# A change to a kernel

A Trainium2 kernel in raw Bass. Each change is traced through the code before it is run; then its result is given, and at the end why.

## The inputs

The reference program's inputs, by name, type and shape:

~~~text
L0_attn_hidden_state: float32 [8, 256, 128]
L0_attn_attention_mask: int32 [4, 256]
L0_attn_w_q: float32 [128, 128]
L0_attn_w_k: float32 [128, 128]
L0_attn_w_v: float32 [128, 128]
L0_attn_w_o: float32 [128, 128]
L0_ffn_ln1_g: float32 [128]
L0_ffn_ln1_b: float32 [128]
L0_ffn_attn_w: float32 [128, 128]
L0_ffn_ln2_g: float32 [128]
L0_ffn_ln2_b: float32 [128]
L0_ffn_gate_w: float32 [8, 128]
L0_ffn_gate_proj: float32 [8, 512, 128]
L0_ffn_up_proj: float32 [8, 512, 128]
L0_ffn_down_proj: float32 [8, 128, 512]
~~~

## The kernel

This version passes the check below. Parts that the changes do not touch are left out, as marked.

~~~python
from contextlib import ExitStack
import concourse.bass as bass
from concourse import mybir
P = 128
F32 = mybir.dt.float32
BF16 = mybir.dt.bfloat16
U32 = mybir.dt.uint32
I32 = mybir.dt.int32
ALU = mybir.AluOpType
ACT = mybir.ActivationFunctionType
AX = mybir.AxisListType
EPS = 1e-5
HEADS = 16
HD = 8
# ... lines 15 to 17 left out
EXPERTS = 8
TOP = 2
LAG = 2
RING = 4
ROW = 132
C_IDENT, C_UPPER, C_ONES, C_IOTA, C_REGION, C_DEST = 0, 128, 256, 384, 400, 416
C_LOWER, C_STEP, C_TILE, C_PAD, C_SHARE, C_END = 424, 488, 504, 544, 676, 684
class Batch:
    def __init__(self, n, parity, pair):
        self.n, self.parity, self.pair = n, parity, pair
    def plus(self, d):
        p = self.parity + d
        return Batch(self.n + d, p % 2, self.pair + p // 2)
def fixed(n):
    return Batch(n, n % 2, n // 2)
class Tile:
    def __init__(self, n, slot, round_):
        self.n, self.slot, self.parity, self.round = n, slot, slot % 2, round_
    def plus(self, d):
        s = self.slot + d
        return Tile(self.n + d, s % RING, self.round + s // RING)
def fixed_tile(n):
    return Tile(n, n % RING, n // RING)
def block_kernel(nc, x, wqk, wv, wo, attn_w, gate_w, norms, gate_up, down, consts, out):
    NB, S, D = x.shape
    QT = S // P
    NT = NB * QT
    TOKENS = NB * S
    INTER = down.shape[1] // EXPERTS
    IC = INTER // P
    REGION = TOKENS + P
# ... lines 49 to 54 left out
    xs = nc.dram_tensor("routed_rows", [EXPERTS * REGION + P, ROW], F32, kind="Internal").ap()
# ... lines 56 to 58 left out
    with ctx:
        def sb(name, shape, dt=F32):
            return ctx.enter_context(nc.sbuf_tensor(name, shape, dt))
        def bank(name):
            return ctx.enter_context(nc.psum_tensor(name, [P, 512], F32))
        def sem(name):
            return ctx.enter_context(nc.semaphore(name))
        cst = sb("cst", [P, C_END])
        ident = cst[:, C_IDENT:C_IDENT + P]
        iota8 = cst[:, C_IOTA:C_IOTA + 16].rearrange("p (t e) -> p t e", e=EXPERTS)
        region_base = cst[:, C_REGION:C_REGION + 16]
        ident_b = sb("ident_b", [P, P], BF16)
# ... lines 71 to 76 stand in the diff
        wqk_sb = sb("wqk_sb", [P, 2, P])
        wv_sb = sb("wv_sb", [P, P])
        wo_sb = sb("wo_sb", [P, P])
        attn_w_sb = sb("attn_w_sb", [P, P])
        gate_w_sb = sb("gate_w_sb", [P, EXPERTS])
        norms_sb = sb("norms_sb", [P, 4])
        x_sb = sb("x_sb", [P, NT, D])
        x2_sb = sb("x2_sb", [P, NT, D])
        h_sb = sb("h_sb", [P, NT, D])
        x_st = sb("x_st", [P, NT, 6])
        x_mv = sb("x_mv", [P, NT, 2])
        x_ve = sb("x_ve", [P, NT])
# ... lines 89 to 94 left out
        stacks = sb("stacks", [P, 2, 2, HEADS, S], BF16)
        q_stack, k_stack = stacks[:, 0], stacks[:, 1]
# ... lines 97 to 99 left out
        v_aug = sb("v_aug", [P, 2, QT, HEADS, 32])
# ... lines 101 to 125 left out
        rows = sb("rows", [P, 2, QT, TOP, ROW])
# ... lines 127 to 130 left out
        chosen = sb("chosen", [P, TOP, QT, EXPERTS])
        chosen_b = sb("chosen_b", [P, 2, QT, EXPERTS], BF16)
        in_batch = sb("in_batch", [P, EXPERTS], BF16)
        before = sb("before", [P, 2, EXPERTS], BF16)
        gap = sb("gap", [P, QT])
        gap_e = sb("gap_e", [P, QT])
# ... lines 137 to 143 stand in the diff
        n_tiles = sb("n_tiles", [P, EXPERTS])
        tile_lo = sb("tile_lo", [P, EXPERTS, EXPERTS])
        tile_end = sb("tile_end", [P, EXPERTS])
# ... lines 147 to 155 left out
        rows_in = sb("rows_in", [P, RING, ROW])
        w_now = sb("w_now", [P, 2, 2 * INTER])
        rT = sb("rT", [P, 2, P])
        silu = sb("silu", [P, 2, INTER])
        hidT = sb("hidT", [P, 2, INTER])
# ... lines 161 to 175 stand in the diff
        s_cst, s_wqk, s_wvo, s_wffn = sem("consts_in"), sem("wqk_in"), sem("small_weights_in"), sem("ffn_weights_in")
        s_xin = [sem("x_in_0"), sem("x_in_1"), sem("x_in_rest")]
        s_const_b, s_stack_ones, s_vzero, s_rows0 = sem("bf16_consts"), sem("stack_ones"), sem("v_ones"), sem("rows_cleared")
        s_xst, s_xmv, s_xve, s_xr = sem("x_stats"), sem("x_mean_var"), sem("x_var_eps"), sem("x_rstd")
        s_xnb, s_xnow, s_ynb, s_znb, s_hnb = sem("x_bias"), sem("x_scales_at_hand"), sem("y_bias"), sem("z_bias"), sem("h_bias")
        s_xn, s_xnT_ps, s_xnT = sem("x_normed"), sem("xT_in_psum"), sem("xT_in_sbuf")
        s_qk_ps, s_hi, s_rest, s_mid, s_lo = sem("qk_in_psum"), sem("high_part"), sem("rest_after_high"), sem("middle_part"), sem("low_part")
        s_parts = [sem("parts_in_dram_0"), sem("parts_in_dram_1")]
        s_stack = [[sem(f"stack_in_{p}{f}") for f in range(2)] for p in range(2)]
        s_v_ps, s_v = sem("v_in_psum"), sem("v_in_sbuf")
        s_smax_ps, s_smax = sem("max_scores_in_psum"), sem("max_found")
        s_sh_hi, s_sh, s_shT_ps, s_shT = sem("shift_high"), sem("shift_low"), sem("shiftT_in_psum"), sem("shiftT_in_sbuf")
        s_shin = [sem("shift_rows_in_0"), sem("shift_rows_in_1")]
        s_sexp_ps, s_exp, s_pv = sem("exp_scores_in_psum"), sem("probs_ready"), sem("pv_group_done")
        s_u = sem("pv_bank_copied")
        s_uT, s_den, s_ctx = sem("ctx_tile_in_psum"), sem("denominators_inverted"), sem("ctx_tile_ready")
        s_ctxT_ps, s_ctxT, s_y_ps, s_y = sem("ctxT_in_psum"), sem("ctxT_in_sbuf"), sem("y_in_psum"), sem("y_in_sbuf")
        s_yst, s_ymv, s_yve, s_yr, s_yn, s_x2 = sem("y_stats"), sem("y_mean_var"), sem("y_var_eps"), sem("y_rstd"), sem("y_normed"), sem("x2_ready")
        s_zst, s_zmv, s_zve, s_zr, s_z, s_zn = sem("x2_stats"), sem("x2_mean_var"), sem("x2_var_eps"), sem("x2_rstd"), sem("z_ready"), sem("z_normed")
        s_znT_ps, s_znT, s_aw_ps, s_h = sem("znT_in_psum"), sem("znT_in_sbuf"), sem("attn_w_in_psum"), sem("h_ready")
        s_hst, s_hmv, s_hve, s_hr, s_hn = sem("h_stats"), sem("h_mean_var"), sem("h_var_eps"), sem("h_rstd"), sem("h_normed")
        s_tT_ps, s_tT, s_lg_ps, s_lg = sem("tT_in_psum"), sem("tT_in_sbuf"), sem("logits_in_psum"), sem("logits_in_sbuf")
        s_top, s_idx, s_oh, s_chb, s_inb, s_bef = sem("top_values"), sem("top_indices"), sem("one_hots"), sem("chosen_bf16"), sem("batch_counted"), sem("counts_before")
        s_gap, s_gape, s_gaps, s_w0, s_w1 = sem("logit_gap"), sem("gap_exp"), sem("gap_sum"), sem("weight_0"), sem("weight_1")
        s_pl_ps, s_pl, s_slot = sem("places_in_psum"), sem("chosen_places_in_sbuf"), sem("slots_ready")
        s_hn2, s_dst = sem("rows_copied"), sem("destinations_written")
        s_scat = [sem("rows_scattered_0"), sem("rows_scattered_1")]
        s_cnt_ps, s_tab = sem("counts_in_psum"), sem("table_step")
        s_pad = sem("padding_written")
        s_rin = [sem(f"rows_in_{i}") for i in range(RING)]
        s_wn, s_rT_ps, s_rT = sem("expert_weights_placed"), sem("rowsT_in_psum"), sem("rowsT_in_sbuf")
# ... lines 207 to 216 stand in the diff
        def tile_at(b, t):
            return at(b.n * QT + t)
        def scattered(b):
            return SCATTER * (b.pair + 1) + 16 * b.parity
        def wait(eng, s, value, own=False):
            if not isinstance(value, int) or value > 0:
                eng.wait_ge(s, value)
                if own and not isinstance(value, int):
                    eng.nop(nofuse=True)
        def pipeline(eng, step):
            step(fixed(-1), a=True, m=True, e=False, c=False, d=False, first=True)
            step(fixed(0), a=True, m=True, e=True, c=False, d=False)
# ... lines 229 to 234 left out
            step(fixed(NB), a=False, m=False, e=False, c=True, d=True)
            step(fixed(NB + 1), a=False, m=False, e=False, c=False, d=True)
        def max_turn(s, m, e, h):
            if h < LAG:
                return (s, HEADS - LAG + h) if e else None
            return (s.plus(1), h - LAG) if m else None
        def tiles(eng, body):
            for n in range(RING):
                body(fixed_tile(n), first=n == 0)
            with eng.Fori(1, TILES // RING - 1) as i:
                for slot in range(RING):
                    body(Tile(i * RING + slot, slot, i))
# ... lines 247 to 257 stand in the diff
        def _(sp):
            sp.dma_start(x_sb[:, 0:QT, :], x[0].rearrange("(t p) d -> p t d", p=P)).then_inc(s_xin[0], 16)
            sp.dma_start(cst[:, :], consts).then_inc(s_cst, 16)
            sp.dma_start(wqk_sb[:, :, :], wqk).then_inc(s_wqk, 16)
            sp.dma_start(x_sb[:, QT:2 * QT, :], x[1].rearrange("(t p) d -> p t d", p=P)).then_inc(s_xin[1], 16)
            sp.dma_start(wv_sb[:, :], wv).then_inc(s_wvo, 16)
            sp.dma_start(wo_sb[:, :], wo).then_inc(s_wvo, 16)
            sp.dma_start(attn_w_sb[:, :], attn_w).then_inc(s_wvo, 16)
            sp.dma_start(gate_w_sb[:, :], gate_w).then_inc(s_wvo, 16)
            sp.dma_start(norms_sb[:, :], norms).then_inc(s_wvo, 16)
            sp.dma_start(x_sb[:, 2 * QT:NT, :], x[2:NB].rearrange("b (t p) d -> p (b t) d", p=P)).then_inc(s_xin[2], 16)
            def send_parts(b):
                wait(sp, s_lo, b.n + 1, own=True)
                for f in range(2):
                    sp.dma_start(parts_dram[b.parity, f].rearrange("w i c t -> c (w i) t"),
                                 parts[64 * f:64 * f + 64, b.parity].rearrange("c w i t -> c (w i) t")).then_inc(s_parts[f], 16)
            def stack(b, f, between=lambda: None):
                wait(sp, s_parts[f], 16 * (b.n + 1), own=True)
                wait(sp, s_sexp_ps, (b.n - 2) * HEADS + HD * f + HD, own=True)
                k_parts = parts_dram[b.parity, f, 1].rearrange("i (d s) t -> (i d) (s t)", s=HD)
                sp.dma_start(k_stack[0:STACK, b.parity, HD * f:HD * f + HD, :],
                             k_parts.unsqueeze(0).to_broadcast([PARTS, PARTS * HD, HD * S])).then_inc(s_stack[b.parity][f], 16)
                for i in range(PARTS):
                    if i == 1:
                        between()
                    q_part = parts_dram[b.parity, f, 0, i].rearrange("(d s) t -> d (s t)", s=HD)
                    sp.dma_start(q_stack[24 * i:24 * i + 24, b.parity, HD * f:HD * f + HD, :],
                                 q_part.unsqueeze(0).to_broadcast([PARTS, HD, HD * S])).then_inc(s_stack[b.parity][f], 16)
            def shift_rows(b, f):
                wait(sp, s_shT, 2 * b.n + f + 1, own=True)
                sp.dma_start(q_stack[STACK:STACK + SHIFT_ROWS, b.parity, HD * f:HD * f + HD, :], shiftT[:, f, :]
# ... lines 289 to 297 stand in the diff
                    send_parts(s.plus(2))
                    stack(s.plus(2), 0, between=lambda: shift_rows(s.plus(1), 0))
                elif m:
# ... lines 301 to 320 stand in the diff
                wait(sp, s_aux, t.n - RING + 1, own=True)
                sp.dma_start(rows_in[:, t.slot, :], xs[bass.ds(row, P), :]).then_inc(s_rin[t.slot], 16)
            tiles(sp, load_rows)
            for s_ in s_ysc:
# ... lines 325 to 346 stand in the diff
                pe.wait_ge(s_sh, 2 * b.n + f + 1)
                before_this()
                for t in range(QT):
# ... lines 350 to 352 left out
            def x_T(b, before_this):
                wait(pe, s_xn, QT * b.n + QT)
                before_this()
                for t in range(QT):
                    last = nc.tensor.transpose(ps_a[:, t * P:t * P + P], xn[:, t, :], ident)
                last.then_inc(s_xnT_ps, 1)
            def project_qk(b):
                wait(pe, s_xnT, b.n + 1)
                for w in range(2):
                    last = nc.tensor.matmul(ps_a[:, w * S:w * S + S], wqk_sb[:, w, :], xnT[:, b.parity, :], start=True, stop=True)
                last.then_inc(s_qk_ps, 1)
# ... lines 364 to 430 left out
            def step(s, a, m, e, c, d, first=False):
                A, M, C, D_ = s.plus(2), s.plus(1), s.plus(-1), s.plus(-2)
                nothing = lambda: None
# ... lines 434 to 439 stand in the diff
                        max_scores(*turn)
                    if e:
                        exp_scores(s, h)
                    if h == 0 and c:
                        pv(C, 3)
                    if h == 2 and c:
# ... lines 446 to 453 stand in the diff
                        if not m:
                            wait(pe, s_pl, D_.n)
                        zn_T(D_)
                    if h == 4 and c:
                        wait(pe, s_ctx, 2 * C.n + 1)
# ... lines 459 to 467 stand in the diff
                    if h == 6 and c:
                        ctx_T(C)
                    if h == 8 and c:
                        two_tiles(C, ps_c, s_ctxT, C.n + 1, ctxT, wo_sb[:, :], P, s_y_ps)
                    if h == 9 and m:
                        project_v(M, (lambda: wait(pe, s_rest, A.n + 1)) if a else (lambda: wait(pe, s_shT, 2 * s.n + 2)))
# ... lines 474 to 477 left out
                    if h == 11 and m:
                        shift_T(M, 0, lambda: wait(pe, s_v, M.n + 1))
# ... lines 480 to 486 left out
            pe.wait_ge(s_cst, 16)
            pe.wait_ge(s_const_b, 3)
            pe.wait_ge(s_wqk, 16)
            pe.wait_ge(s_wvo, 16 * 5)
# ... lines 491 to 533 left out
        def _(act):
            def x_T(b):
                wait(act, s_xnT_ps, b.n + 1)
                nc.scalar.copy(xnT[:, b.parity, :], ps_a[:, 0:S]).then_inc(s_xnT, 1)
            def high_part(b):
                wait(act, s_qk_ps, b.n + 1)
                nc.scalar.copy(parts[:, b.parity, :, 0, :], ps_a[:, :].rearrange("p (w t) -> p w t", w=2)).then_inc(s_hi, 1)
            def middle_part(b):
                wait(act, s_rest, b.n + 1)
                nc.scalar.copy(parts[:, b.parity, :, 1, :], rest1[:, :, :]).then_inc(s_mid, 1)
            def normed(src, dst, r, nb, done):
                for t in range(QT):
                    nc.scalar.activation(dst(t), src(t), ACT.Identity, bias=nb(t), scale=r(t)).then_inc(done, 1)
            def x_normed(b):
                wait(act, s_xnow, b.n + 1)
                wait(act, s_xnT_ps, b.n)
                now = x_now[:, b.parity]
                normed(lambda t: x_sb[:, tile_at(b, t), :], lambda t: xn[:, t, :],
                       lambda t: now[:, 0, t:t + 1], lambda t: now[:, 1, t:t + 1], s_xn)
# ... lines 553 to 568 left out
            def exps(b, h):
# ... lines 570 to 572 left out
                act.wait_ge(s_sexp_ps, b.n * HEADS + h + 1)
# ... lines 574 to 590 left out
            def gap_exp(b):
                wait(act, s_gap, b.n + 1)
                nc.scalar.activation(gap_e[:, :], gap[:, :], ACT.Exp).then_inc(s_gape, 1)
            def step(s, a, m, e, c, d, first=False):
                A, M, C, D_ = s.plus(2), s.plus(1), s.plus(-1), s.plus(-2)
# ... lines 596 to 621 stand in the diff
                    if h == 8 and c:
                        y_out(C)
                    if h == 9 and m:
                        v_out(M)
                    if h == 9 and d:
                        affine(D_, s_tT_ps, tT[:, :], s_tT, 2)
                    if h == 10 and e:
                        pv_out(s, 0)
                    if h == 11 and c:
# ... lines 631 to 638 stand in the diff
                wait(act, s_up, t.n - 1)
                nc.scalar.activation(rT[:, t.parity, :], ps_rT[t.parity][:, 0:P], ACT.Identity, bias=norms_sb[:, 3:4],
                                     scale=norms_sb[:, 2:3]).then_inc(s_rT, 1)
            def silu_of(t, first=False, last=False):
                if first:
                    row_T(t)
                if not last:
                    row_T(t.plus(1))
                wait(act, s_gate, t.n + 1)
# ... lines 648 to 653 stand in the diff
                for t in range(QT):
                    nc.vector.bn_stats(st[:, t, :], src(t)).then_inc(s_st, 1)
                wait(dve, s_st, 2 * b.n + 2, own=True)
                for t in range(QT):
                    nc.vector.bn_aggr(mv[:, t, :], st[:, t, :]).then_inc(s_mv, 1)
            def x_stats(first, last):
                for t in range(first, last):
                    nc.vector.bn_stats(x_st[:, t, :], x_sb[:, t, :]).then_inc(s_xst, 1)
                dve.wait_ge(s_xst, last)
                for t in range(first, last):
                    nc.vector.bn_aggr(x_mv[:, t, :], x_st[:, t, :]).then_inc(s_xmv, 1)
            def x_scales(b):
                dve.wait_ge(s_xnb, min(b.n + 1, 3) if isinstance(b.n, int) else 3)
                nc.vector.tensor_copy(x_now[:, b.parity], x_rn[:, :, tiles_of(b)]).then_inc(s_xnow, 1)
            def zn_of(b):
                wait(dve, s_zr, b.n + 1)
                for t in range(QT):
                    nc.vector.tensor_scalar(zn[:, t, :], x2_sb[:, tile_at(b, t), :], z_mv[:, t, 0:1], z_r[:, 1, t:t + 1],
                                            ALU.subtract, ALU.mult).then_inc(s_zn, 1)
            def rest_of(b):
                wait(dve, s_hi, b.n + 1)
                wait(dve, s_lo, b.n)
                nc.vector.tensor_tensor(rest1[:, :, :], ps_a[:, :].rearrange("p (w t) -> p w t", w=2), parts[:, b.parity, :, 0, :],
                                        ALU.subtract).then_inc(s_rest, 1)
# ... lines 678 to 723 left out
            def both_choices(b):
                wait(dve, s_oh, b.n + 1)
                nc.vector.tensor_tensor(chosen_b[:, b.parity], chosen[:, 0], chosen[:, 1], ALU.add).then_inc(s_chb, 1)
            def slots_and_counts(b):
                wait(dve, s_pl_ps, b.n + 1)
                nc.vector.tensor_tensor(place_c[:, :, :], chosen[:, :, :, :].rearrange("p c t e -> p c (t e)"),
                                        ps_d[:, 0:16].unsqueeze(1).to_broadcast([P, TOP, 16]), ALU.mult).then_inc(s_pl, 1)
                wait(dve, s_chb, b.n + 1)
                nc.vector.tensor_tensor(in_batch[:, :], chosen_b[:, b.parity, 0, :], chosen_b[:, b.parity, 1, :], ALU.add).then_inc(s_inb, 1)
                wait(dve, s_pl, b.n + 1)
                with nc.allow_low_precision(reason="the sum is a whole number below 2 ** 24"):
                    nc.vector.tensor_reduce(slot[:, b.parity, :], place_c[:, :, :].rearrange("p c (t e) -> p (c t) e", e=EXPERTS),
                                            AX.X, ALU.add).then_inc(s_slot, 1)
                wait(dve, s_inb, b.n + 1)
                nc.vector.tensor_tensor(before[:, 1 - b.parity, :], before[:, b.parity, :], in_batch[:, :], ALU.add).then_inc(s_bef, 1)
            def step(s, a, m, e, c, d, first=False):
                A, M, C, D_ = s.plus(2), s.plus(1), s.plus(-1), s.plus(-2)
                if first:
# ... lines 742 to 747 stand in the diff
                    if h == 0 and a and not first:
                        x_scales(A)
                    turn = max_turn(s, m, e, h)
# ... lines 751 to 763 left out
                        ctx_tile(C, 1)
                    if h == 4 and d:
                        wait(dve, s_z, 2 * D_.n + 2)
# ... lines 767 to 773 stand in the diff
                    if h == 9 and c:
                        wait(dve, s_y, C.n + 1, own=True)
                        stats(C, lambda t: y_sb[:, t, :], y_st, y_mv, s_yst, s_ymv)
                    if h == 10 and m:
                        shift_low(M, 0)
                    if h == 11 and d:
                        logits_out(D_)
                    if h == 11 and m:
                        shift_out(M, 0)
# ... lines 783 to 788 left out
                    if h == 13 and c:
                        wait(dve, s_x2, C.n + 1, own=True)
                        stats(C, lambda t: x2_sb[:, tile_at(C, t), :], z_st, z_mv, s_zst, s_zmv)
                    if h == 15 and d:
                        slots_and_counts(D_)
            dve.wait_ge(s_cst, 16)
            nc.vector.tensor_copy(ident_b[:, :], ident).then_inc(s_const_b, 1)
            nc.vector.tensor_copy(upper_b[:, :], cst[:, C_UPPER:C_UPPER + P]).then_inc(s_const_b, 1)
            nc.vector.tensor_copy(ones_b[:, :], cst[:, C_ONES:C_ONES + P]).then_inc(s_const_b, 1)
            nc.vector.tensor_copy(before[:, 0, :], cst[:, C_SHARE:C_END]).then_inc(s_bef, 1)
            dve.wait_ge(s_bef, 1)
# ... lines 800 to 805 stand in the diff
                steps[0] += 1
                instruction.then_inc(s_tab, 1)
                dve.wait_ge(s_tab, steps[0])
            def row_of(column, n):
                return cst[:, column:column + n]
            tri = row_of(C_LOWER, EXPERTS * EXPERTS).rearrange("p (a b) -> p a b", b=EXPERTS)
            dve.wait_ge(s_cnt_ps, 1)
            link(nc.vector.tensor_tensor(cnt[:, :], ps_c[:, 0:EXPERTS], region_base[:, 0:EXPERTS], ALU.subtract))
            link(nc.vector.tensor_tensor(tile_gt[:, :, :], cnt[:, :].unsqueeze(2).to_broadcast([P, EXPERTS, 16]),
                                         row_of(C_STEP, 16).unsqueeze(1).to_broadcast([P, EXPERTS, 16]), ALU.is_gt))
            link(nc.vector.tensor_reduce(n_tiles[:, :], tile_gt[:, :, :], AX.X, ALU.add))
# ... lines 817 to 839 left out
            def hidden(t):
# ... lines 841 to 844 left out
                nc.vector.tensor_tensor(hidT[:, p, :], ps_up[p][:, :], silu[:, p, :], ALU.mult).then_inc(s_hid, 1)
            def result(t):
# ... lines 847 to 849 left out
                nc.vector.tensor_scalar(res[:, p, :], ps_res[t.parity][:, 0:P], weight[:, p:p + 1], None, ALU.mult).then_inc(s_res, 1)
            def place_weights(t):
                col = dve.value_load(table[0:1, 1, at(t.n)], min_val=0, max_val=(EXPERTS - 1) * 2 * INTER)
                wait(dve, s_up, t.n - 1)
                nc.vector.tensor_copy(w_now[:, t.parity, :], gate_up_sb[:, bass.ds(col, 2 * INTER)]).then_inc(s_wn, 1)
            def tile_elementwise(t, first=False, last=False):
                if first:
                    place_weights(t)
                if not last:
                    place_weights(t.plus(1))
                aux(t)
                hidden(t)
                if not first:
                    result(t.plus(-1))
# ... lines 864 to 887 stand in the diff
                wait(pool, s_mv, 2 * b.n + 2, own=True)
                nc.gpsimd.tensor_scalar(ve[:, :], mv[:, :, 1], EPS, None, ALU.add).then_inc(s_ve, 1)
                nc.gpsimd.tensor_scalar(nm[:, :], mv[:, :, 0], -1.0, None, ALU.mult).then_inc(s_ve, 1)
                wait(pool, s_ve, 2 * b.n + 2, own=True)
                nc.gpsimd.tensor_tensor(r[:, :], ve[:, :], neg_half[:, 0:QT], ALU.pow).then_inc(s_r, 1)
                wait(pool, s_r, b.n + 1, own=True)
                nc.gpsimd.tensor_tensor(nb[:, :], nm[:, :], r[:, :], ALU.mult).then_inc(s_nb, 1)
            def low_part(b):
                wait(pool, s_mid, b.n + 1, own=True)
                nc.gpsimd.tensor_tensor(parts[:, b.parity, :, 2, :], rest1[:, :, :], parts[:, b.parity, :, 1, :],
                                        ALU.subtract).then_inc(s_lo, 1)
            def x_rstd(first, last, count):
                pool.wait_ge(s_xmv, last)
                nc.gpsimd.tensor_scalar(x_ve[:, first:last], x_mv[:, first:last, 1], EPS, None, ALU.add).then_inc(s_xve, 1)
                nc.gpsimd.tensor_scalar(neg_mean[:, first:last], x_mv[:, first:last, 0], -1.0, None, ALU.mult).then_inc(s_xve, 1)
                pool.wait_ge(s_xve, 2 * count)
                nc.gpsimd.tensor_tensor(x_rn[:, 0, first:last], x_ve[:, first:last], neg_half[:, 0:last - first], ALU.pow).then_inc(s_xr, 1)
                pool.wait_ge(s_xr, count)
                nc.gpsimd.tensor_tensor(x_rn[:, 1, first:last], neg_mean[:, first:last], x_rn[:, 0, first:last],
                                        ALU.mult).then_inc(s_xnb, 1)
            def x2(b):
                wait(pool, s_yn, 2 * b.n + 2, own=True)
                nc.gpsimd.tensor_tensor(x2_sb[:, tiles_of(b), :], yn[:, :, :], x_sb[:, tiles_of(b), :], ALU.add).then_inc(s_x2, 1)
# ... lines 911 to 920 left out
            def copy_rows(b):
                wait(pool, s_hn, 2 * b.n + 2, own=True)
                nc.gpsimd.tensor_scalar(rows[:, b.parity, :, 1, 0:P], rows[:, b.parity, :, 0, 0:P], 1.0, 0.0, ALU.mult, ALU.add).then_inc(s_hn2, 1)
                at = rows[:, b.parity, :, :, P + 1]
                nc.gpsimd.tensor_scalar(at, at, float(2 * S), None, ALU.add).then_inc(s_dst, 1)
            def weights(b):
                wait(pool, s_gape, b.n + 1, own=True)
                nc.gpsimd.tensor_scalar(gap_s[:, :], gap_e[:, :], 1.0, None, ALU.add).then_inc(s_gaps, 1)
                wait(pool, s_gaps, b.n + 1, own=True)
                nc.gpsimd.tensor_tensor(rows[:, b.parity, :, 0, P], gap_s[:, :], neg_one[:, :], ALU.pow).then_inc(s_w0, 1)
                wait(pool, s_w0, b.n + 1, own=True)
                nc.gpsimd.tensor_tensor(rows[:, b.parity, :, 1, P], gap_e[:, :], rows[:, b.parity, :, 0, P], ALU.mult).then_inc(s_w1, 1)
            def scatter(b):
                wait(pool, s_hn2, b.n + 1, own=True)
                wait(pool, s_dst, b.n + 1, own=True)
                wait(pool, s_w1, b.n + 1, own=True)
                wait(pool, s_slot, b.n + 1, own=True)
                for k in range(TOP):
                    for t in range(QT):
                        j = k * QT + t
                        nc.gpsimd.indirect_dma_start(
                            out=xs[:, :], out_offset=bass.IndirectOffsetOnAxis(ap=slot[:, b.parity, j:j + 1], axis=0),
                            in_=rows[:, b.parity, t, k, :], in_offset=None,
                            bounds_check=EXPERTS * REGION - 1, oob_is_err=False).then_inc(s_scat[b.parity], 16)
            def step(s, a, m, e, c, d, first=False):
# ... lines 946 to 958 stand in the diff
                if c:
                    rstd(C, y_mv, y_ve, neg_mean_y, y_r, y_nb, s_ymv, s_yve, s_yr, s_ynb)
                    x2(C)
                    z_rstd(C)
                if d:
                    weights(D_)
                    scatter(D_)
            nc.gpsimd.memset(neg_half[:, :], -0.5).then_inc(s_stack_ones, 1)
# ... lines 967 to 985 stand in the diff
                p = t.slot
                wait(pool, s_res, t.n + 1, own=True)
                nc.gpsimd.indirect_dma_start(
                    out=ys[:, :], out_offset=bass.IndirectOffsetOnAxis(ap=dest[:, p:p + 1], axis=0),
                    in_=res[:, p, :], in_offset=None,
                    bounds_check=TOP * TOKENS - 1, oob_is_err=False).then_inc(s_ysc[p], 16)
            def tile_moves(t, first=False, last=False):
                if not first:
                    scatter_results(t.plus(-1))
# ... lines 995 to 1010 stand in the diff
    c[:, C_UPPER:C_UPPER + P] = np.triu(np.ones((P, P)), 1)
    c[:, C_ONES:C_ONES + P] = 1.0
    c[:, C_IOTA:C_IOTA + 16] = np.tile(np.arange(EXPERTS), 2)
    c[:, C_REGION:C_REGION + 16] = np.tile(np.arange(EXPERTS) * region, 2)
    for parity in range(2):
        for t in range(2):
            for k in range(TOP):
                c[:, C_DEST + parity * 4 + t * 2 + k] = k * tokens + (parity - 2) * batch + t * P + np.arange(P)
    c[:, C_LOWER:C_LOWER + 64] = np.tril(np.ones((EXPERTS, EXPERTS))).reshape(-1)
    c[:, C_STEP:C_STEP + 16] = np.arange(16) * P
    c[:, C_TILE:C_TILE + C_PAD - C_TILE] = np.arange(C_PAD - C_TILE)
# ... lines 1022 to 1024 left out
def layouts(np, v):
# ... lines 1026 to 1031 left out
    gate_up = np.stack([gate, up], axis=2).reshape(d, -1)
    down = v["L0_ffn_down_proj"].transpose(0, 2, 1)
    down = down.reshape(EXPERTS, -1, P, d).transpose(2, 0, 1, 3).reshape(P, -1)
# ... lines 1035 to 1056 left out
~~~

## The check

Each version is built for the chip and then run in the instruction-level simulator with its race detector on. The run must end, and the outputs must be finite and agree with the reference within bounds. A version can fail by a data race, a semaphore race, a deadlock, NaN or inf, wrong values, a read of memory that it has not written, or a refusal by the build. The simulator fills memory that was never written with NaN and refuses most reads of bytes that still belong to an earlier tile.

## Change 1, to the kernel above

~~~diff
--- before.py
+++ after.py
@@ -71,6 +71,7 @@
         upper_b = sb("upper_b", [P, P], BF16)
         ones_b = sb("ones_b", [P, P], BF16)
         neg_half = sb("neg_half", [P, NT])
+        table_loaded = sb("table_loaded", [P, 1])
         neg_one = sb("neg_one", [P, QT])
         neg_mean = sb("neg_mean", [P, NT])
         neg_mean_y, neg_mean_z, neg_mean_h = sb("neg_mean_y", [P, QT]), sb("neg_mean_z", [P, QT]), sb("neg_mean_h", [P, QT])
@@ -137,7 +138,7 @@
         gap_s = sb("gap_s", [P, QT])
         place_c = sb("place_c", [P, TOP, 16])
         slot = sb("slot", [P, 2, TOP * QT], U32)
-        gate_up_sb = stacks[:, :, :, :, :].rearrange("p w a h s -> p (w a h s)").bitcast(F32)
+        gate_up_sb = sb("gate_up_sb", [P, EXPERTS * 2 * INTER])
         down_sb = sb("down_sb", [P, EXPERTS * INTER])
         cnt = sb("cnt", [P, EXPERTS])
         tile_gt = sb("tile_gt", [P, EXPERTS, 16])
@@ -161,15 +162,16 @@
         dest = sb("dest", [P, RING], U32)
         weight = sb("weight", [P, RING])
         res = sb("res", [P, RING, D])
-        ya = sb("ya", [P, 2, TOP, QT, D])
-        o1 = sb("o1", [P, 2, QT, D])
-        o2 = sb("o2", [P, 2, QT, D])
-        o_st = sb("o_st", [P, 2, QT, 6])
-        o_mv = sb("o_mv", [P, 2, QT, 2])
-        o_ve = sb("o_ve", [P, 2, QT])
-        o_r = sb("o_r", [P, 2, QT])
-        on = sb("on", [P, 2, QT, D])
-        x3 = sb("x3", [P, 2, QT, D])
+        room = stacks[:, :, :, :, :].rearrange("p w a h s -> p (w a h s)").bitcast(F32)
+        ya = room[:, 0:TOP * NT * D].rearrange("p (c t d) -> p c t d", c=TOP, d=D)
+        o1 = on = room[:, TOP * NT * D:(TOP + 1) * NT * D].rearrange("p (t d) -> p t d", d=D)
+        o2 = x3 = room[:, (TOP + 1) * NT * D:(TOP + 2) * NT * D].rearrange("p (t d) -> p t d", d=D)
+        o_st = sb("o_st", [P, RING, QT, 6])
+        o_mv = sb("o_mv", [P, RING, QT, 2])
+        o_ve = sb("o_ve", [P, RING, QT])
+        neg_mean_o = sb("neg_mean_o", [P, RING, QT])
+        o_r = sb("o_r", [P, RING, QT])
+        o_nb = sb("o_nb", [P, RING, QT])
         ps = [bank(f"ps{i}") for i in range(8)]
         ps_max, ps_exp, ps_pv, ps_a, ps_c, ps_d = ps[0:2], ps[2:4], ps[4], ps[5], ps[6], ps[7]
         ps_gate, ps_up, ps_rT, ps_res = ps[0:2], ps[2:4], ps[4:6], ps[6:8]
@@ -207,10 +209,10 @@
         s_gate, s_up, s_silu, s_hid = sem("gate_in_psum"), sem("up_in_psum"), sem("silu_ready"), sem("hidden_ready")
         s_res_ps, s_aux, s_res = sem("result_in_psum"), sem("weight_and_destination"), sem("result_ready")
         s_ysc = [sem(f"results_scattered_{i}") for i in range(RING)]
-        s_ya = [sem("results_in_0"), sem("results_in_1")]
+        s_ya = [sem(f"results_in_{i}") for i in range(RING)]
         s_o1, s_o2, s_ost, s_omv, s_ove, s_or, s_on, s_x3 = (sem("h_plus_first"), sem("ffn_out"), sem("ffn_stats"), sem("ffn_mean_var"),
                                                             sem("ffn_var_eps"), sem("ffn_rstd"), sem("ffn_normed"), sem("x3_ready"))
-        s_out = [sem("out_written_0"), sem("out_written_1")]
+        s_onb, s_out = sem("ffn_bias"), sem("out_written")
         block = ctx.enter_context(nc.Block())
         def tiles_of(b):
             return at(b.n * QT, QT)
@@ -247,11 +249,9 @@
             for n in range(TILES - RING, TILES):
                 body(fixed_tile(n), last=n == TILES - 1)
         def batches(eng, body):
-            body(fixed(0))
-            body(fixed(1))
-            with eng.Fori(1, NB // 2) as i:
-                body(Batch(i * 2, 0, i))
-                body(Batch(i * 2 + 1, 1, i))
+            with eng.Fori(0, NB // RING) as i:
+                for slot in range(RING):
+                    body(Tile(i * RING + slot, slot, i))
         def at(n, k=1):
             return slice(n, n + k) if isinstance(n, int) else bass.ds(n, k)
         @block.sync
@@ -289,9 +289,13 @@
                              ).then_inc(s_shin[f], 16)
             def step(s, a, m, e, c, d, first=False):
                 if first:
-                    send_parts(s.plus(1))
-                    stack(s.plus(1), 0)
-                    stack(s.plus(1), 1)
+                    for b in (s.plus(1), s.plus(2)):
+                        send_parts(b)
+                        stack(b, 0)
+                        stack(b, 1)
+                    sp.dma_start(down_sb[:, :], down).then_inc(s_wffn, 16)
+                    shift_rows(s.plus(1), 0)
+                    return
                 if e:
                     shift_rows(s, 1)
                 if a:
@@ -301,20 +305,16 @@
                     shift_rows(s.plus(1), 0)
                 if a:
                     stack(s.plus(2), 1)
-                if first:
-                    sp.dma_start(down_sb[:, :], down).then_inc(s_wffn, 16)
-                if not m and e:
-                    sp.wait_ge(s_sexp_ps, NB * HEADS)
-                    sp.dma_start(gate_up_sb, gate_up).then_inc(s_wffn, 16)
+            sp.dma_start(gate_up_sb[:, :], gate_up).then_inc(s_wffn, 16)
             sp.wait_ge(s_stack_ones, 3)
             pipeline(sp, step)
             sp.wait_ge(s_tab, TABLE_STEPS)
-            for p in range(2):
-                sp.wait_ge(s_scat[p], scattered(fixed(NB - 2 + p)))
             for e_ in range(EXPERTS):
                 row = sp.value_load(pad_at[0:1, e_:e_ + 1], min_val=0, max_val=EXPERTS * REGION - P)
                 sp.dma_start(xs[bass.ds(row, P), :], cst[:, C_PAD:C_PAD + ROW]).then_inc(s_pad, 16)
             sp.wait_ge(s_pad, 16 * EXPERTS)
+            for p in range(2):
+                sp.wait_ge(s_scat[p], scattered(fixed(NB - 2 + p)))
             def load_rows(t, first=False, last=False):
                 row = sp.value_load(table[0:1, 0, at(t.n)], min_val=0, max_val=EXPERTS * REGION)
                 wait(sp, s_rT_ps, t.n - RING + 1, own=True)
@@ -325,22 +325,20 @@
                 sp.wait_ge(s_, TILES // RING * 16)
             ys_v = ys.rearrange("(c b t p) d -> b p c t d", c=TOP, t=QT, p=P)
             out_v = out.rearrange("b (t p) d -> b p t d", p=P)
-            def load(n, p):
+            def load(b):
                 for c in range(TOP):
-                    sp.dma_start(ya[:, p, c, :, :], ys_v[at(n), :, c, :, :].rearrange("b p t d -> (b p) t d")).then_inc(s_ya[p], 16)
+                    sp.dma_start(ya[:, c, tiles_of(b), :], ys_v[at(b.n), :, c, :, :].rearrange("b p t d -> (b p) t d")
+                                 ).then_inc(s_ya[b.slot], 16)
             def store(b):
                 wait(sp, s_x3, b.n + 1, own=True)
-                sp.dma_start(out_v[at(b.n)].rearrange("b p t d -> (b p) t d"), x3[:, b.parity]).then_inc(s_out[b.parity], 16)
-            load(0, 0)
-            load(1, 1)
-            with sp.Fori(0, NB // 2 - 1) as i:
-                for p in range(2):
-                    store(Batch(i * 2 + p, p, i))
-                    load(i * 2 + (p + 2), p)
-            store(fixed(NB - 2))
-            store(fixed(NB - 1))
-            for p in range(2):
-                sp.wait_ge(s_out[p], 16 * (NB // 2))
+                sp.dma_start(out_v[at(b.n)].rearrange("b p t d -> (b p) t d"), x3[:, tiles_of(b), :]).then_inc(s_out, 16)
+            for n in range(RING):
+                load(fixed_tile(n))
+            for n in range(RING, NB):
+                sp.wait_ge(s_onb, n - RING + 1)
+                load(fixed_tile(n))
+            batches(sp, store)
+            sp.wait_ge(s_out, 16 * NB)
         @block.tensor
         def _(pe):
             def shift_T(b, f, before_this):
@@ -434,6 +432,8 @@
                 if first:
                     x_T(M, nothing)
                     project_qk(M)
+                    x_T(A, lambda: wait(pe, s_rest, M.n + 1))
+                    project_qk(A)
                 for h in range(HEADS):
                     turn = max_turn(s, m, e, h)
                     if turn:
@@ -446,8 +446,8 @@
                         wait(pe, s_y, C.n)
                         wait(pe, s_u, 2 * C.n + 2)
                         ctx_tile(C, 0)
-                    if h == 2 and a:
-                        x_T(A, (lambda: wait(pe, s_shT, 2 * s.n + 1)) if e else (lambda: wait(pe, s_rest, M.n + 1)))
+                    if h == 2 and a and e:
+                        x_T(A, lambda: wait(pe, s_shT, 2 * s.n + 1))
                     if h == 3 and e:
                         shift_T(s, 1, (lambda: wait(pe, s_xnT, A.n + 1)) if a else (lambda: wait(pe, s_shT, 2 * s.n + 1)))
                     if h == 2 and d:
@@ -459,9 +459,8 @@
                         ctx_tile(C, 1)
                     if h == 4 and d:
                         two_tiles(D_, ps_d, s_znT, D_.n + 1, znT, attn_w_sb[:, :], P, s_aw_ps)
-                    if h == 5 and a:
-                        if e:
-                            wait(pe, s_shT, 2 * s.n + 2)
+                    if h == 5 and a and e:
+                        wait(pe, s_shT, 2 * s.n + 2)
                         project_qk(A)
                     if h == 5 and e:
                         pv(s, 0)
@@ -596,26 +595,32 @@
                 if first:
                     x_normed(M)
                     x_T(M)
+                    x_normed(A)
                     high_part(M)
                     middle_part(M)
+                    x_T(A)
+                    high_part(A)
+                    middle_part(A)
+                    act.wait_ge(s_vzero, 2)
+                    act.wait_ge(s_wvo, 16 * 5)
                 for h in range(HEADS):
                     if e:
                         exps(s, h)
-                    if h == 0 and a:
+                    if h == 0 and a and e:
                         x_normed(A)
                     if h == 1 and c:
                         pv_out(C, 1)
-                    if h == 2 and a:
+                    if h == 2 and a and e:
                         x_T(A)
                     if h == 2 and d:
                         affine(D_, s_znT_ps, znT[:, :], s_znT, 0)
                     if h == 3 and d:
                         z_of(D_)
-                    if h == 5 and a:
+                    if h == 5 and a and e:
                         high_part(A)
                     if h == 6 and c:
                         ctx_T(C)
-                    if h == 7 and a:
+                    if h == 7 and a and e:
                         middle_part(A)
                     if h == 7 and d:
                         h_normed(D_)
@@ -631,8 +636,8 @@
                         y_normed(C)
                     if h == 14 and d:
                         gap_exp(D_)
-            act.wait_ge(s_vzero, 2)
-            act.wait_ge(s_wvo, 16 * 5)
+            act.wait_ge(s_stack_ones, 1)
+            nc.scalar.activation(table_loaded[:, :], neg_half[:, 0:1], ACT.Exp)
             pipeline(act, step)
             def row_T(t):
                 wait(act, s_rT_ps, t.n + 1)
@@ -648,6 +653,11 @@
                 wait(act, s_hid, t.n - 1)
                 nc.scalar.activation(silu[:, t.parity, :], ps_gate[t.parity][:, :], ACT.Silu).then_inc(s_silu, 1)
             tiles(act, silu_of)
+            def normed_o(b):
+                wait(act, s_onb, b.n + 1)
+                normed(lambda t: o2[:, tile_at(b, t), :], lambda t: on[:, tile_at(b, t), :],
+                       lambda t: o_r[:, b.slot, t:t + 1], lambda t: o_nb[:, b.slot, t:t + 1], s_on)
+            batches(act, normed_o)
         @block.vector
         def _(dve):
             def stats(b, src, st, mv, s_st, s_mv):
@@ -742,6 +752,7 @@
                     x_scales(M)
                     x_scales(A)
                     rest_of(M)
+                    rest_of(A)
                     dve.wait_ge(s_xin[2], 16)
                     x_stats(2 * QT, NT)
                 for h in range(HEADS):
@@ -767,7 +778,7 @@
                         h_out(D_)
                     if h == 5 and d:
                         stats(D_, lambda t: h_sb[:, tile_at(D_, t), :], h_st, h_mv, s_hst, s_hmv)
-                    if h == 6 and a:
+                    if h == 6 and a and e:
                         rest_of(A)
                     if h == 9 and m:
                         shift_high(M, 0)
@@ -800,6 +811,7 @@
             for b in range(2):
                 dve.wait_ge(s_xin[b], 16)
                 x_stats(b * QT, b * QT + QT)
+            nc.vector.memset(k_stack, 1.0).then_inc(s_stack_ones, 1)
             pipeline(dve, step)
             steps = [0]
             def link(instruction):
@@ -864,24 +876,19 @@
                 if last:
                     result(t)
             tiles(dve, tile_elementwise)
-            def add_and_norm(b):
-                n, p = b.n, b.parity
-                dve.wait_ge(s_ya[p], b.pair * 32 + 32)
-                nc.vector.tensor_tensor(o1[:, p], ya[:, p, 0], h_sb[:, tiles_of(b), :], ALU.add).then_inc(s_o1, 1)
+            def add(b):
+                n = b.n
+                dve.wait_ge(s_ya[b.slot], b.round * 32 + 32)
+                nc.vector.tensor_tensor(o1[:, tiles_of(b), :], ya[:, 0, tiles_of(b), :], h_sb[:, tiles_of(b), :], ALU.add).then_inc(s_o1, 1)
                 wait(dve, s_o1, n + 1)
-                nc.vector.tensor_tensor(o2[:, p], ya[:, p, 1], o1[:, p], ALU.add).then_inc(s_o2, 1)
+                nc.vector.tensor_tensor(o2[:, tiles_of(b), :], ya[:, 1, tiles_of(b), :], o1[:, tiles_of(b), :], ALU.add).then_inc(s_o2, 1)
                 wait(dve, s_o2, n + 1, own=True)
                 for t in range(QT):
-                    nc.vector.bn_stats(o_st[:, p, t, :], o2[:, p, t, :]).then_inc(s_ost, 1)
+                    nc.vector.bn_stats(o_st[:, b.slot, t, :], o2[:, tile_at(b, t), :]).then_inc(s_ost, 1)
                 wait(dve, s_ost, n * 2 + 2, own=True)
                 for t in range(QT):
-                    nc.vector.bn_aggr(o_mv[:, p, t, :], o_st[:, p, t, :]).then_inc(s_omv, 1)
-                wait(dve, s_x3, n - 1)
-                wait(dve, s_or, n + 1)
-                for t in range(QT):
-                    nc.vector.tensor_scalar(on[:, p, t, :], o2[:, p, t, :], o_mv[:, p, t, 0:1], o_r[:, p, t:t + 1],
-                                            ALU.subtract, ALU.mult).then_inc(s_on, 1)
-            batches(dve, add_and_norm)
+                    nc.vector.bn_aggr(o_mv[:, b.slot, t, :], o_st[:, b.slot, t, :]).then_inc(s_omv, 1)
+            batches(dve, add)
         @block.gpsimd
         def _(pool):
             def rstd(b, mv, ve, nm, r, nb, s_mv, s_ve, s_r, s_nb):
@@ -946,13 +953,25 @@
                 C, D_ = s.plus(-1), s.plus(-2)
                 if first:
                     low_part(s.plus(1))
+                    low_part(s.plus(2))
+                    nc.gpsimd.memset(neg_one[:, :], -1.0)
+                    nc.gpsimd.memset(v_aug[:, :, :, :, :], 0.0).then_inc(s_vzero, 1)
+                    pool.wait_ge(s_vzero, 1)
+                    nc.gpsimd.memset(v_aug[:, :, :, :, HD:HD + 1], 1.0).then_inc(s_vzero, 1)
+                    nc.gpsimd.memset(rows[:, :, :, :, :], 0.0).then_inc(s_rows0, 1)
+                    pool.wait_ge(s_rows0, 1)
+                    pool.wait_ge(s_cst, 16)
+                    nc.gpsimd.tensor_copy(rows[:, :, :, :, P + 1], cst[:, C_DEST:C_DEST + 8].rearrange("p (a t c) -> p a t c", a=2, t=QT)
+                                          ).then_inc(s_rows0, 1)
+                    pool.wait_ge(s_rows0, 2)
+                    nc.gpsimd.dma_start(xs[EXPERTS * REGION:EXPERTS * REGION + P, :], cst[:, C_PAD:C_PAD + ROW]).then_inc(s_scat[1], 16)
                     x_rstd(2 * QT, NT, 3)
                 if d:
                     prev = D_.plus(-1)
                     if not isinstance(prev.n, int) or prev.n >= 0:
                         wait(pool, s_scat[prev.parity], scattered(prev), own=True)
                     rstd(D_, h_mv, h_ve, neg_mean_h, h_r, h_nb, s_hmv, s_hve, s_hr, s_hnb)
-                if a:
+                if a and e:
                     low_part(s.plus(2))
                 if d:
                     copy_rows(D_)
@@ -967,19 +986,7 @@
             pool.wait_ge(s_stack_ones, 1)
             x_rstd(0, QT, 1)
             x_rstd(QT, 2 * QT, 2)
-            nc.gpsimd.memset(q_stack, 0.0).then_inc(s_stack_ones, 1)
-            nc.gpsimd.memset(k_stack, 1.0).then_inc(s_stack_ones, 1)
-            nc.gpsimd.memset(neg_one[:, :], -1.0)
-            nc.gpsimd.memset(v_aug[:, :, :, :, :], 0.0).then_inc(s_vzero, 1)
-            pool.wait_ge(s_vzero, 1)
-            nc.gpsimd.memset(v_aug[:, :, :, :, HD:HD + 1], 1.0).then_inc(s_vzero, 1)
-            nc.gpsimd.memset(rows[:, :, :, :, :], 0.0).then_inc(s_rows0, 1)
-            pool.wait_ge(s_rows0, 1)
-            pool.wait_ge(s_cst, 16)
-            nc.gpsimd.tensor_copy(rows[:, :, :, :, P + 1], cst[:, C_DEST:C_DEST + 8].rearrange("p (a t c) -> p a t c", a=2, t=QT)
-                                  ).then_inc(s_rows0, 1)
-            pool.wait_ge(s_rows0, 2)
-            nc.gpsimd.dma_start(xs[EXPERTS * REGION:EXPERTS * REGION + P, :], cst[:, C_PAD:C_PAD + ROW]).then_inc(s_scat[1], 16)
+            nc.gpsimd.memset(stacks[:, 0].rearrange("p a h s -> p (a h s)").bitcast(F32), 0.0).then_inc(s_stack_ones, 1)
             pipeline(pool, step)
             pool.wait_ge(s_tab, TABLE_STEPS)
             def scatter_results(t):
@@ -995,16 +1002,25 @@
                 if last:
                     scatter_results(t)
             tiles(pool, tile_moves)
-            def finish(b):
-                n, p = b.n, b.parity
+            def rstd_o(b):
+                n, p = b.n, b.slot
                 wait(pool, s_omv, n * 2 + 2, own=True)
                 nc.gpsimd.tensor_scalar(o_ve[:, p, :], o_mv[:, p, :, 1], EPS, None, ALU.add).then_inc(s_ove, 1)
-                wait(pool, s_ove, n + 1, own=True)
+                nc.gpsimd.tensor_scalar(neg_mean_o[:, p, :], o_mv[:, p, :, 0], -1.0, None, ALU.mult).then_inc(s_ove, 1)
+                wait(pool, s_ove, 2 * n + 2, own=True)
                 nc.gpsimd.tensor_tensor(o_r[:, p, :], o_ve[:, p, :], neg_half[:, 0:QT], ALU.pow).then_inc(s_or, 1)
-                wait(pool, s_on, n * 2 + 2, own=True)
-                wait(pool, s_out[p], b.pair * 16, own=True)
-                nc.gpsimd.tensor_tensor(x3[:, p], on[:, p], x2_sb[:, tiles_of(b), :], ALU.add).then_inc(s_x3, 1)
-            batches(pool, finish)
+                wait(pool, s_or, n + 1, own=True)
+                nc.gpsimd.tensor_tensor(o_nb[:, p, :], neg_mean_o[:, p, :], o_r[:, p, :], ALU.mult).then_inc(s_onb, 1)
+            def finish(b):
+                wait(pool, s_on, b.n * 2 + 2, own=True)
+                nc.gpsimd.tensor_tensor(x3[:, tiles_of(b), :], on[:, tiles_of(b), :], x2_sb[:, tiles_of(b), :], ALU.add).then_inc(s_x3, 1)
+            with pool.Fori(0, NB // RING) as i:
+                for first_ in range(0, RING, 2):
+                    pair = [Tile(i * RING + first_ + k, first_ + k, i) for k in range(2)]
+                    for b in pair:
+                        rstd_o(b)
+                    for b in pair:
+                        finish(b)
 def constants(np, tokens, batch, region):
     c = np.zeros((P, C_END), np.float32)
     c[:, C_IDENT:C_IDENT + P] = np.eye(P)
~~~

### Trace

1. The hunks, in order.
- Buffers: `table_loaded` is new. `gate_up_sb` gets its own tile. `ya`, `o1`/`on`, `o2`/`x3` become views of `stacks`. `o_*` grow to RING slots, with new `neg_mean_o` and `o_nb`.
- Semaphores: `s_ya` has four members, `s_out` is one, `s_onb` is new.
- `batches` becomes a loop of RING slots per trip.
- SP: batches 0 and 1 are both stacked in the first step, `gate_up` is loaded early, the pad writes precede the `s_scat` waits, and the final load/store is rewritten.
- PE, ACT, DVE, Pool: batch 1's projection chain moves into the `first` branch. ACT gets an early Exp. The `k_stack` memset moves from Pool to DVE, and the Pool memsets move later.
- Tail: `add` on DVE, `normed_o` on ACT, `rstd_o`/`finish` on Pool.

2. Shapes. `ps_a` is 512 wide and holds `2 * S`, so S=256 and QT=2. `ps_gate[...][:, :]` fills a `silu` row, so INTER=512. `stacks` is 2·2·16·256 bf16, 32 KiB, or 8192 fp32. `gate_up_sb` is 8·1024 fp32, also 32 KiB. `room` needs 4·NT·128 fp32, which fits for NT up to 16 (NB=8). Growth is 32 KiB less 12 KiB for the removed `ya`, `o1`, `o2`, `on`, `x3`. The total cannot be formed from the printed lines.

3. First step, s=-1, M=0, A=1: do the engines cycle?
- PE: `x_T(0)`, `project_qk(0)`, then `x_T(1)` after `s_rest`≥1 and `s_xn`≥4, then `project_qk(1)` after `s_xnT`≥2.
- ACT: `x_normed(1)` waits `s_xnow`≥2 and `s_xnT_ps`≥1, then `high_part(0)`, `middle_part(0)`, `x_T(1)`, `high_part(1)`, `middle_part(1)`.
- DVE: `rest_of(1)` waits `s_hi`≥2 and `s_lo`≥1.
- Pool: `low_part(0)` waits `s_mid`≥1, `low_part(1)` waits 2.
Each wait points to earlier work. `ps_a` is overwritten only after `s_rest`≥1, and `rest1` only after `s_lo`≥1, which follows both its readers. No cycle.

4. SP in that step: `stack(1, 1)` waits (1-2)·16+8+8=0, so nothing. `stack(0, ·)` has negative values. `shift_rows(0, 0)` waits `s_shT`≥1, which DVE reaches after the stacks land. The `return` skips nothing due, as batch 1's stack has been done. In step 0, `x_T(2)` waits `s_shT`≥1 and `project_v(M)` of the first step waits `s_rest`≥2, now produced earlier. Consistent.

5. Moved Pool memsets. `v_aug` is written before ACT's `act.wait_ge(s_vzero, 2)`, which now precedes the head loop. The `rows` chain waits on `s_rows0` 1 and 2 by Pool alone. Both semaphores have a single incrementing engine, so the counts keep their meaning.

6. `s_stack_ones`. Before, all three increments came from Pool, in program order: `neg_half`, `q_stack`, `k_stack`. Now they are:
- Pool: `nc.gpsimd.memset(neg_half[:, :], -0.5).then_inc(s_stack_ones, 1)`;
- Pool: the fp32 zero memset of `stacks[:, 0]`;
- DVE: `nc.vector.memset(k_stack, 1.0).then_inc(s_stack_ones, 1)`.
The waits are `sp.wait_ge(s_stack_ones, 3)`, `pool.wait_ge(s_stack_ones, 1)` and the new `act.wait_ge(s_stack_ones, 1)`. The value 3 needs all three, so SP is sound. Can 1 be reached without `neg_half`?

7. What precedes the DVE memset: `dve.wait_ge(s_cst, 16)`, the constant copies, `s_bef`, then `s_xin[0]`, `s_xin[1]` and `x_stats`, which waits on DVE's own `s_xst`. All are fed by SP's DMAs or by DVE itself. None depends on Pool's `neg_half` memset. The Trainium skill's architecture page says each engine has its own instruction stream and that they synchronize only through semaphores. So the DVE increment and the `neg_half` increment are unordered, and either can raise the count to 1.

8. Consequence. ACT's `nc.scalar.activation(table_loaded[:, :], neg_half[:, 0:1], ACT.Exp)` can be released by DVE's increment, with `neg_half` unwritten. Pool's wait guards `x_rstd`, whose `ALU.pow` reads `neg_half[:, 0:last - first]`. That wait too can be met by DVE's increment, and the GPSIMD page of the Trainium skill states that consecutive Pool instructions are no barrier between cores. Does a later wait protect them? `pool.wait_ge(s_xmv, last)` and `s_xve` say nothing of `neg_half` by count. On ACT nothing else stands between. In likely timing Pool's small memset comes far ahead of DVE's, which waits for DMAs, so values would probably be right; the order is still not held by the semaphore.

9. Pad writes before the scatter waits. Each covers 128 rows from `pad_at`; REGION is TOKENS+P, so a pad starting at a region's count would stay inside the region and past the scattered rows. The lines that compute `pad_at` are left out. `load_rows` still follows both waits.

10. Tail, NB=8. `load(4)` waits `s_onb`≥1, so slot 0's `o_mv` has been consumed before DVE's batch 4 passes `s_ya[0]`≥64. The `s_ya[0]` count cannot pass 32 before batch 0's wait, as `s_onb` depends on it. Pool's order is `rstd_o(0)`, `rstd_o(1)`, `finish(0)`, `finish(1)`; `finish(0)` waits `s_on`≥2, so ACT is done with `o_r`/`o_nb` slot 0 before `rstd_o(4)`. `on` overwrites `o1` only after `s_onb`, past the read that made `o2`. `x3` overwrites `o2` after ACT's reads. The last trip, n=7, waits `s_omv`≥16, `s_on`≥16, and SP ends on `s_out`≥128. All closed.

11. `room` over `stacks`: SP issues the loads after all `s_ysc` waits, which follow the whole expert phase and hence PE's last score reads. `gate_up_sb` has its own bytes and its DMA has no earlier reader; `s_wffn` still totals 32. The DVE memset of a bf16 SBUF view and the Pool memset of an aligned fp32 view are both legal.

12. Weighing. Everything but step 7 closes on printed lines. The wait for 1 on `s_stack_ones` is met by increments of two unordered engines, and DVE's increment is unordered with both waits; this holds on every schedule as a matter of ordering. A race on `neg_half` is the same fault seen at the bytes, arising only if DVE comes first. The forecast is a semaphore race, with a smaller chance that the detector accepts the observed order.

Verdict before the run: it fails with a semaphore race (chance of passing: 22 in 100).

### Result

The version failed with a semaphore race.

~~~text
SemaphoreRace: DVE (I-3577) increments semaphore 108:stack_ones from 1 to 2 and is not ordered after Activation (I-2687)'s wait for it >= 1, which can be met by Pool (I-5039) (incremented it to 1) and also by this update: on hardware the wait may pass after either.
~~~

## Trying a fix

Steps 6 to 8 found this fault: DVE I-3577 is the `k_stack` memset, Activation I-2687 the wait for 1, and Pool I-5039 the `neg_half` memset. DVE's increment must follow Pool's first; a DVE wait before the memset protects both waits for 1 and keeps SP's total of 3.

~~~diff
--- before.py
+++ after.py
@@ -812,4 +812,5 @@
                 dve.wait_ge(s_xin[b], 16)
                 x_stats(b * QT, b * QT + QT)
+            dve.wait_ge(s_stack_ones, 1)
             nc.vector.memset(k_stack, 1.0).then_inc(s_stack_ones, 1)
             pipeline(dve, step)
~~~

With the wait, only the `neg_half` memset can raise the count to 1. DVE's increment follows it, and Pool's second follows Pool's own wait, so both are ordered after the counted one. That first memset waits for nothing, so no cycle arises. The total stays 3 and no space is added. The remaining risk is a fault hidden so far, in the early pad writes, the first step or the tail. Chance of passing: 79 in 100.

The patched version passed the check.

The pass confirms that one DVE wait makes the wait for 1 unambiguous, in the simulator only; the patched version was not run on a chip. It cures the fault and gives up little: `k_stack`'s memset now waits for a memset whose data it does not read. "DVE's increment must follow Pool's first" is too strong: a semaphore of its own for `neg_half`, with SP's wait lowered to 2, would also serve.

## Why change 1 failed

The rule behind the message is that an update that could also meet a wait races when it is ordered neither after the wait nor after the increments that the wait counted. Either order makes it safe. Before the change Pool made all three increments, and its own wait for 1 stood before the later two.

On a chip, an early ACT pass (not run) would put Exp of garbage in `table_loaded`, which no line reads. Pool's `ALU.pow` stays safe. All operands start at partition 0, each core finishes its memset share before the next instruction (GPSIMD page), and `s_xve` needs every core. So only the checker objects.

The trace in hindsight. The forecast was right, and steps 6 and 7 decided it.

Step 3 is false in "`ps_a` is overwritten only after `s_rest`≥1": `project_qk(0)` also overwrites it, after `s_xnT`≥1. In PE's `first` branch only `x_T(1)` waits for `s_rest`≥1.

Step 8 misses in "say nothing of `neg_half` by count" that the `s_xve` wait does order the `pow` after the memset, core by core.

Step 9 rested on left-out `pad_at` lines and step 4 on left-out score lines. Step 10 assumed NB=8, and step 2 could not form the memory total. So step 12 is false in "Everything but step 7 closes on printed lines". The failure leaves those doubts open; the patched version keeps that code, and its pass settles them for the simulator.

To carry over. When a change moves one of several increments of a semaphore to another engine, recheck every wait on it for less than the full count: an increment that is ordered neither after such a wait nor after the increments that it counts may meet it in place of the intended one.
